# Multi-block network: gated delta attention, mixture-of-experts and RWKV mixing phases

A Trainium2 kernel in raw Bass, and a series of changes to it. Each change is traced through the code, then its result is given.

The kernel runs its phases one after another, and each phase opens a `Space` with its own buffers, semaphores and one instruction stream per engine. In `gdn_main` a software pipeline walks 16 sequences of 4 chunks; one step finishes the previous chunk, inverts a triangular matrix for the current chunk in levels 1 to 6, and prepares the chunk ahead. The tensor engine fills eight PSUM banks: W0 to W3 shared by many products in the order recorded in `uses`, and Y and Z banks for the levels. The Scalar and Vector engines drain the banks, and GPSIMD does elementwise work in SBUF. Per-bank `filled` and `drained` counts, together with the `made` semaphores, order most producers against their consumers.

## The inputs

The reference program's inputs, by name, type and shape:

~~~text
L0_attn_a_x: float32 [16, 512, 128]
L0_attn_a_Wq: float32 [128, 1024]
L0_attn_a_Wk: float32 [128, 1024]
L0_attn_a_Wv: float32 [128, 1024]
L0_attn_a_Wb: float32 [128, 8]
L0_attn_a_Wa: float32 [128, 8]
L0_attn_a_A_log: float32 [8]
L0_attn_a_dt_bias: float32 [8]
L0_attn_a_Wg: float32 [128, 1024]
L0_attn_a_o_norm_w: float32 [128]
L0_attn_a_Wo: float32 [1024, 128]
L0_attn_a_W_fc: float32 [128, 512]
L0_attn_a_W_proj: float32 [512, 128]
L0_attn_b_ln1_g: float32 [128]
L0_attn_b_ln1_b: float32 [128]
L0_attn_b_ln2_g: float32 [128]
L0_attn_b_ln2_b: float32 [128]
L0_attn_b_tm_mix_k: float32 [128]
L0_attn_b_tm_mix_v: float32 [128]
L0_attn_b_tm_mix_r: float32 [128]
L0_attn_b_time_decay: float32 [128]
L0_attn_b_time_first: float32 [128]
L0_attn_b_wk: float32 [128, 128]
L0_attn_b_wv: float32 [128, 128]
L0_attn_b_wr: float32 [128, 128]
L0_attn_b_wo: float32 [128, 128]
L0_attn_b_cm_mix_k: float32 [128]
L0_attn_b_cm_mix_r: float32 [128]
L0_attn_b_cwk: float32 [128, 512]
L0_attn_b_cwv: float32 [512, 128]
L0_attn_b_cwr: float32 [128, 128]
L0_ffn_Wg: float32 [128, 8]
L0_ffn_W1: float32 [8, 128, 512]
L0_ffn_b1: float32 [8, 512]
L0_ffn_W2: float32 [8, 512, 128]
L0_ffn_b2: float32 [8, 128]
~~~

## The kernel

This version passes the check below. Parts that the changes do not touch are left out, as marked.

~~~python
import numpy as np
import concourse.bass as bass
from concourse import mybir
from contextlib import ExitStack
F32 = mybir.dt.float32
I32 = mybir.dt.int32
ALU = mybir.AluOpType
ACT = mybir.ActivationFunctionType
AX = mybir.AxisListType
P = 128
B, S, D = 16, 512, 128
NT = B * S // P
TPB = S // P
H, DK = 8, 128
HG = 4
NG = H // HG
FF = 512
NF = FF // P
E = 8
CAP = 2 * B * S // E
SEG = E * B // P * S
LEVELS = 7
BITS = 30
def bc(ap, n):
    return ap.unsqueeze(2).to_broadcast([ap.shape[0], ap.shape[1], n])
# ... lines 26 to 36 left out
class Space:
    def __init__(self, nc, tag):
        self.nc, self.tag, self.ctx, self.sems = nc, tag, ExitStack(), []
# ... lines 40 to 47 left out
    def sb(self, name, shape, dt=F32):
        return self.ctx.enter_context(self.nc.sbuf_tensor(f"{self.tag}_{name}", shape, dt))
    def ps(self, name, shape=(P, 512)):
        return self.ctx.enter_context(self.nc.psum_tensor(f"{self.tag}_{name}", list(shape), F32))
    def sem(self, name):
        self.sems.append(self.nc.alloc_semaphore(f"{self.tag}_{name}"))
        return self.sems[-1]
# ... lines 55 to 62 left out
        def _(sp):
            sp.dma_start(M.X[:, :, :], I["x"].rearrange("b (t p) d -> p (b t) d", p=P)).then_inc(loaded, 16)
            sp.wait_ge(loaded, 16)
        @block.scalar
        def _(act):
            act.dma_start(M.ident[:, :], I["ident"]).then_inc(padded, 16)
            act.wait_ge(padded, 16)
        @block.vector
        def _(dve):
            nc.vector.memset(M.HT[:, :, 0:1], 0.0)
# ... lines 73 to 157 left out
        def _(act):
            for k in range(1 if eps2 is None else 2):
                act.wait_ge(var_ready, k + 1)
                nc.scalar.activation(root[:, :], tmp[:, :], ACT.Sqrt).then_inc(root_ready, 1)
            act.wait_ge(scale_ready, 1)
            with act.Fori(0, B // 2) as i:
                for p in range(2):
                    act.wait_ge(turned_ready, 2 * i + p + 1)
                    for j in range(TPB):
                        t = (2 * i + p) * TPB + j
                        last = nc.scalar.activation(stage[p][:, j, :], src[:, bass.ds(t, 1), :].rearrange("p a d -> p (a d)"),
                                                    ACT.Identity, bias=shift[:, bass.ds(t, 1)], scale=s12[:, bass.ds(t, 1)])
                    last.then_inc(staged, 1)
        @block.tensor
        def _(pe):
            pe.sem_inc(turned_ready, 2)
            with pe.Fori(0, B // 2) as i:
                for p in range(2):
                    pe.wait_ge(staged, 2 * i + p + 1)
                    pe.wait_ge(copied, 2 * i + p + 1)
                    for j in range(TPB):
                        last = nc.tensor.transpose(turned[p][:, j * P:(j + 1) * P], stage[p][:, j, :], M.ident[:, :])
                    last.then_inc(turned_ready, 1)
def gdn_gates(nc, M, I, T, alpha_dram):
    Q = NT * H // P
    with Space(nc, "gg") as s:
# ... lines 184 to 194 left out
        z_dram = nc.dram_tensor("gates_z_dram", [2, NT * H, P], F32, kind="Internal").ap()
        end_dram = nc.dram_tensor("gates_end_dram", [NT * H], F32, kind="Internal").ap()
# ... lines 197 to 230 left out
        def _(pe):
            pe.wait_ge(loaded, 64)
            with pe.Fori(0, B // 2) as i:
                for p in range(2):
                    pe.wait_ge(z_copied, 2 * i + p + 1)
                    nc.tensor.matmul(pz[p][:, :], wba[:, :], M.HT[:, bass.ds(2 * i + p, 1), 1:1 + S].rearrange("p a n -> p (a n)"),
                                     start=True, stop=True).then_inc(z_ready, 1)
            pe.wait_ge(act_ready, 3)
            for q in range(Q):
                nc.tensor.transpose(pt[0][:, q * P:(q + 1) * P], zb[:, q, :], M.ident[:, :])
            pe.wait_ge(g_ready, 1)
            for q in range(Q):
                last = nc.tensor.transpose(pt[1][:, q * P:(q + 1) * P], g_row[:, q, :], M.ident[:, :])
            last.then_inc(turned, 1)
        @block.scalar
        def _(act):
            act.wait_ge(z_in, 32)
            nc.scalar.activation(a_rate[:, :], a_rate[:, :], ACT.Exp).then_inc(act_ready, 1)
            nc.scalar.activation(small[:, :], flat(za), ACT.Abs, bias=dt_bias[:, :]).then_inc(chain, 1)
            act.wait_ge(chain, 1)
            nc.scalar.activation(small[:, :], small[:, :], ACT.Exp, scale=-1.0).then_inc(act_ready, 1)
            nc.scalar.activation(flat(zb), flat(zb), ACT.Sigmoid).then_inc(act_ready, 1)
            act.wait_ge(chain, 2)
            nc.scalar.activation(log[:, :], grown[:, :], ACT.Ln).then_inc(act_ready, 1)
            act.wait_ge(alpha_ready, 1)
            nc.scalar.activation(flat(za), log[:, :], ACT.Exp).then_inc(act_ready, 1)
        @block.vector
        def _(dve):
# ... lines 259 to 294 left out
def gdn_phase(nc, M, I):
    alpha_dram = nc.dram_tensor("alpha_dram", [NT * H, P], F32, kind="Internal").ap()
# ... lines 297 to 304 left out
def gdn_main(nc, M, I, T, alpha_dram):
    with Space(nc, "gd") as s:
# ... lines 307 to 310 left out
        mask_t = s.sb("mask_t", [P, LEVELS, P], I32)
        four_ident = s.sb("four_ident", [P, HG, P])
        eps_q = s.sb("eps_q", [P, 1])
        eps_1 = s.sb("eps_1", [P, 1])
        ht = s.sb("ht", [P, P])
        alpha = s.sb("alpha", [P, H * P])
        group = lambda name: [s.sb(f"{name}{g}", [P, HG, P]) for g in range(NG)]
        (q_s, q_t, k_t, decay, decay_b, neg_lt, inv, y_s, state, state_g, rhs, delta_d, o_t) = (group(n) for n in (
            "q_s", "q_t", "k_t", "decay", "decay_b", "neg_lt", "inv", "y_s", "state", "state_g", "rhs", "delta_d", "o_t"))
        sq_q, sq_k = o_t, delta_d
        delta = decay_b
        k_s, z_s, v_s, attn_t, inv_t, o = ([group(f"{n}{par}_") for par in range(2)] for n in (
            "k_s", "z_s", "v_s", "attn_t", "inv_t", "o"))
        end_decay = [s.sb(f"end_decay{par}", [P, NG, HG]) for par in range(2)]
        sum_sq, root, unit = (s.sb(n, [P, NG, 2, HG]) for n in ("sum_sq", "root", "unit"))
        o_sum, o_root, o_unit = (s.sb(n, [P, NG, HG]) for n in ("o_sum", "o_root", "o_unit"))
        LV = range(1, LEVELS)
        PREV, CUR, AHEAD = -1, 0, 1
        order = [("E", PREV), ("q", AHEAD), ("PD", PREV), ("dS", PREV), ("k", AHEAD), ("v", AHEAD), ("z", AHEAD),
                 ("KS", CUR), ("QS", CUR), ("k_t", AHEAD), ("o_t", PREV), ("q_t", AHEAD), ("KK", AHEAD),
                 ("L0", AHEAD), ("KQ", AHEAD)]
        role = dict(order)
        place, uses = {}, {f"W{n}": [] for n in range(4)}
        for i, (use, _) in enumerate(order):
            for g in range(NG):
                name = f"W{NG * (i % 2) + g}"
                place[use, g] = name, len(uses[name])
                uses[name].append((use, g))
        role["out"] = PREV
        place["out", 0] = "W2", len(uses["W2"])
        uses["W2"].append(("out", 0))
        for g in range(NG):
            uses[f"Y{g}"] = [(f"Y{l}", g) for l in LV]
            uses[f"Z{g}"] = [(f"Z{l}", g) for l in LV]
        bank = {n: s.ps(n) for n in uses}
        filled = {n: s.sem(f"filled_{n}") for n in uses}
        drained = {n: s.sem(f"drained_{n}") for n in uses}
        made = {n: s.sem(n) for n in ("ht_copied", "squares", "sums", "roots", "units", "k_unit", "q_unit", "inv_init",
                                      "state_decayed", "scanned", "decay_beta", "w_grown", "w_t0", "rhs_ready",
                                      "delta_decayed", "o_squares", "o_sums", "o_roots", "o_units",
                                      "o_gated", "o_normed")}
        loaded, prepared, alpha_in, wait_taken, copy_wait_taken = (
            s.sem(n) for n in ("loaded", "prepared", "alpha_in", "wait_taken", "copy_wait_taken"))
        block = s.block()
        flat = lambda x: x[:, :, :].rearrange("p h n -> p (h n)")
        hs = lambda g: slice(g * HG, (g + 1) * HG)
        LOW, HIGH = 0, 1
        def half(x, l, which):
            return x.rearrange("p h (a two s) -> p h a two s", two=2, s=1 << l)[:, :, :, which, :]
        def packed(ps, l):
            return ps.rearrange("p (h a s) -> p h a s", h=HG, s=1 << l)
        def shift(b, c, n):
            c += n
            return (b - 1, c + TPB) if c < 0 else (b + 1, c - TPB) if c >= TPB else (b, c)
        def past(use, g, b, c):
# ... lines 366 to 370 left out
            return len(uses[name]) * (TPB * b + c + 1) + at
        def bank_of(use, g):
            return f"{use[0]}{g}" if use[0] in "YZ" else place[use, g][0]
        def wait_full(eng, use, g, b, c):
            eng.wait_ge(filled[bank_of(use, g)], past(use, g, b, c) + 1)
        def wait_drained(eng, use, g, b, c):
            eng.wait_ge(drained[bank_of(use, g)], past(use, g, b, c) + 1)
        def wait_free(eng, use, g, b, c):
            n = past(use, g, b, c)
            if not (isinstance(n, int) and n == 0):
                eng.wait_ge(drained[bank_of(use, g)], n)
        def wait_made(eng, name, b, c, g):
            if name in ("rhs_ready", "state_decayed"):
                assert c > 0
                eng.wait_ge(made[name], NG * (TPB - 1) * b + NG * (c - 1) + g + 1)
            else:
                eng.wait_ge(made[name], NG * (TPB * b + c) + g + 1)
        def wait_grown(eng, b, c, l, g):
            eng.wait_ge(made["w_grown"], NG * (LEVELS - 1) * (TPB * b + c) + NG * l + g + 1)
        def per_token(table, b, c, g):
            return table[:, bass.ds(b * TPB + c, 1), hs(g)].rearrange("p a h -> p (a h)")
        def schedule(eng, step):
            def at(b, c, prev=True, cur=True, ahead=True):
                step(b, c, shift(b, c, -1) if prev else None, cur, shift(b, c, 1) if ahead else None)
            at(-1, TPB - 1, prev=False, cur=False)
            at(0, 0, prev=False)
            with eng.Fori(0, B - 1) as b:
                for c in range(1, TPB + 1):
                    at(*shift(b, c, 0))
            for c in range(1, TPB):
                at(B - 1, c, ahead=c + 1 < TPB)
            at(B, 0, cur=False, ahead=False)
        @block.sync
        def _(sp):
            for n, name in enumerate(("Wq", "Wk", "Wv", "Wg")):
                sp.dma_start(w_all[:, n, :], I[name]).then_inc(loaded, 16)
            sp.dma_start(wo[:, :, :], I["Wo"].rearrange("(h p) d -> p h d", p=P)).then_inc(loaded, 16)
            sp.dma_start(o_norm[:, :], I["o_norm_w"].rearrange("(p a) -> p a", a=1)).then_inc(loaded, 16)
            sp.dma_start(mask_w[:, :, :], I["mask_w"]).then_inc(loaded, 16)
            sp.dma_start(mask_t[:, :, :], I["mask_t"]).then_inc(loaded, 16)
            row = lambda t: alpha_dram[bass.ds(t * H, H), :].rearrange("h n -> (h n)").partition_broadcast(P)
            sp.dma_start(alpha[:, :], row(0)).then_inc(alpha_in, 16)
            with sp.Fori(1, NT) as t:
                sp.wait_ge(made["scanned"], NG * t)
                sp.dma_start(alpha[:, :], row(t)).then_inc(alpha_in, 16)
        @block.tensor
        def _(pe):
            def fill(use, g, b, c, product):
                wait_free(pe, use, g, b, c)
                for h in range(HG):
                    last = product(bank[bank_of(use, g)][:, h * P:(h + 1) * P], h)
                last.then_inc(filled[bank_of(use, g)], 1)
            def mm(lhsT, rhs_):
                return lambda out, h: nc.tensor.matmul(out, lhsT[:, h, :], rhs_[:, h, :], start=True, stop=True)
            def mm_half(lhsT, rhs_, l, which):
                return lambda out, h: nc.tensor.matmul(
                    out, lhsT[:, h, :], half(rhs_[:, :, :], l, which)[:, h, :, :], start=True, stop=True)
            def turn(x):
                return lambda out, h: nc.tensor.transpose(out, x[:, h, :], M.ident[:, :])
            def project(name, n, g, b, c):
                wait_free(pe, name, g, b, c)
                wait_made(pe, "ht_copied", b, c, NG - 1)
                nc.tensor.matmul(bank[bank_of(name, g)][:, :], ht[:, :], w_all[:, n, g * 512:(g + 1) * 512],
                                 start=True, stop=True).then_inc(filled[bank_of(name, g)], 1)
            def turn_k(g, b, c):
                wait_made(pe, "k_unit", b, c, g)
                fill("k_t", g, b, c, turn(k_s[c % 2][g]))
            def turn_q(g, b, c):
                wait_made(pe, "q_unit", b, c, g)
                fill("q_t", g, b, c, turn(q_s[g]))
            def keys_keys(g, b, c):
                wait_drained(pe, "k_t", g, b, c)
                fill("KK", g, b, c, mm(k_t[g], k_t[g]))
            def keys_queries(g, b, c):
                wait_drained(pe, "q_t", g, b, c)
                fill("KQ", g, b, c, mm(k_t[g], q_t[g]))
            def turn_l(g, b, c):
                wait_drained(pe, "KK", g, b, c)
                fill("L0", g, b, c, turn(neg_lt[g]))
            def keys_state(g, b, c):
                wait_drained(pe, "dS", g, *shift(b, c, -1))
                fill("KS", g, b, c, mm(k_t[g], state[g]))
            def queries_state(g, b, c):
                fill("QS", g, b, c, mm(q_t[g], state[g]))
# ... lines 455 to 468 left out
            def turn_o(g, b, c):
                wait_made(pe, "o_normed", b, c, g)
                fill("o_t", g, b, c, turn(o[c % 2][g]))
            def output(b, c):
                wait_free(pe, "out", 0, b, c)
                for g in range(NG):
                    for h in range(HG):
                        last = nc.tensor.matmul(bank[bank_of("out", 0)][:, 0:D], o_t[g][:, h, :], wo[:, g * HG + h, :],
                                                start=(g + h == 0), stop=(g == NG - 1 and h == HG - 1))
                last.then_inc(filled[bank_of("out", 0)], 1)
            def skip(use, g, b, c):
                wait_free(pe, use, g, b, c)
                pe.sem_inc(filled[bank_of(use, g)], 1)
            run = {"E": error, "PD": probs_delta, "dS": state_step, "KS": keys_state, "QS": queries_state, "o_t": turn_o,
                   "k_t": turn_k, "q_t": turn_q, "KK": keys_keys, "KQ": keys_queries, "L0": turn_l}
            for n, name in enumerate("qkvz"):
                run[name] = lambda g, b, c, name=name, n=n: project(name, n, g, b, c)
            def step(b, c, prev, cur, ahead):
                tiles = {PREV: prev, CUR: (b, c) if cur and c else None, AHEAD: ahead}
                def both(*names):
                    for use in names:
                        for g in range(NG):
                            one(use, g)
                def one(use, g):
                    tile = tiles[role[use]]
                    if tile:
                        run[use](g, *tile)
                    else:
                        skip(use, g, *shift(b, c, role[use]))
                def low(l):
                    if cur:
                        for g in range(NG):
                            wait_grown(pe, b, c, l - 1, g)
                            fill(f"Y{l}", g, b, c, mm(neg_lt[g], inv[g]))
                def high(l):
                    if cur:
                        for g in range(NG):
                            wt = inv_t[c % 2][g]
                            wait_drained(pe, f"Y{l}", g, b, c)
                            wait_free(pe, f"Z{l}", g, b, c)
                            if l == 1:
                                wait_made(pe, "w_t0", b, c, g)
                            if l < LEVELS - 1:
                                for h in range(HG):
                                    mm_half(wt, y_s[g], l, LOW)(bank[f"Z{g}"][:, h * 64:(h + 1) * 64], h)
                            for h in range(HG):
                                last = mm_half(y_s[g], wt, l, HIGH)(bank[f"Z{g}"][:, 256 + h * 64:256 + (h + 1) * 64], h)
                            last.then_inc(filled[f"Z{g}"], 1)
                both("E")
                low(1)
                both("q")
                high(1)
                both("PD")
                low(2)
                both("dS")
                high(2)
                both("k")
                low(3)
                both("v")
                high(3)
                both("z")
                low(4)
                both("KS")
                high(4)
                both("QS")
                low(5)
                both("k_t")
                high(5)
                both("o_t", "q_t")
                low(6)
                both("KK")
                high(6)
                both("L0", "KQ")
                if prev:
                    output(*prev)
                else:
                    skip("out", 0, *shift(b, c, PREV))
            pe.wait_ge(loaded, 16 * 8)
            pe.wait_ge(prepared, 3)
            schedule(pe, step)
        def passed(eng, use, g, b, c):
            wait_full(eng, use, g, b, c)
            eng.sem_inc(drained[bank_of(use, g)], 1)
        @block.scalar
        def _(act):
            def step(b, c, prev, cur, ahead):
                def copy_out(use, tile, dest, func=ACT.Copy):
                    for g in range(NG):
                        if tile:
                            wait_full(act, use, g, *tile)
                            nc.scalar.activation(flat(dest[g]), bank[bank_of(use, g)][:, :], func).then_inc(drained[bank_of(use, g)], 1)
                        else:
                            passed(act, use, g, *shift(b, c, role[use]))
                par, other = c % 2, (c + 1) % 2
                def level(l):
                    if cur:
                        for g in range(NG):
                            wait_full(act, f"Y{l}", g, b, c)
                            nc.scalar.activation(half(y_s[g][:, :, :], l, LOW), half(bank[f"Y{g}"][:, :].rearrange("p (h n) -> p h n", n=P), l, LOW),
                                                 ACT.Copy).then_inc(drained[f"Y{g}"], 1)
                level(1)
                copy_out("q", ahead, q_s, ACT.Silu)
                level(2)
                if prev:
                    for g in range(NG):
                        wait_full(act, "dS", g, *prev)
                copy_out("k", ahead, k_s[other], ACT.Silu)
                level(3)
                copy_out("v", ahead, v_s[other], ACT.Silu)
                if prev:
                    for g in range(NG):
                        wait_made(act, "o_gated", *prev, g)
                copy_out("z", ahead, z_s[other], ACT.Silu)
                level(4)
                for g in range(NG):
                    if prev:
                        wait_made(act, "o_sums", *prev, g)
                        nc.scalar.activation(o_root[:, g, :], o_sum[:, g, :], ACT.Sqrt, bias=eps_1[:, :], scale=1.0 / DK).then_inc(made["o_roots"], 1)
                for g in range(NG):
                    if ahead:
                        wait_made(act, "sums", *ahead, g)
                        nc.scalar.activation(root[:, g, 0, :], sum_sq[:, g, 0, :], ACT.Sqrt, bias=eps_q[:, :], scale=float(DK))
                        nc.scalar.activation(root[:, g, 1, :], sum_sq[:, g, 1, :], ACT.Sqrt, bias=eps_1[:, :]).then_inc(made["roots"], 1)
                for g in range(NG):
                    if ahead:
                        nc.scalar.activation(flat(inv_t[other][g]), flat(four_ident), ACT.Copy)
                level(5)
                copy_out("k_t", ahead, k_t)
                copy_out("o_t", prev, o_t)
                level(6)
                copy_out("q_t", ahead, q_t)
                for g in range(NG):
                    if ahead:
                        nc.scalar.activation(flat(inv[g]), flat(four_ident), ACT.Copy).then_inc(made["inv_init"], 1)
            act.wait_ge(prepared, 3)
            schedule(act, step)
        @block.gpsimd
        def _(pool):
            tt = nc.gpsimd.tensor_tensor
            def stage(b, c, cur):
                if cur:
                    wait_full(pool, "z", NG - 1, *cur)
                pool.sem_inc(copy_wait_taken, 1)
                nc.gpsimd.tensor_copy(ht[:, :], M.HT[:, bass.ds(b, 1), c * P + 1:c * P + 1 + P].rearrange("p a n -> p (a n)")).then_inc(made["ht_copied"], NG)
            def decays(b, c):
                for g in range(NG):
                    wait_made(pool, "scanned", b, c, g)
                    pool.sem_inc(copy_wait_taken, 1)
                    nc.gpsimd.tensor_copy(end_decay[c % 2][:, g, :].unsqueeze(2), decay[g][:, :, P - 1:P])
                    tt(decay_b[g][:, :, :], decay[g][:, :, :], bc(per_token(T.minus_beta, b, c, g), P), ALU.mult).then_inc(made["decay_beta"], 1)
            def decay_delta(g, b, c):
                wait_drained(pool, "E", g, b, c)
                tt(delta_d[g][:, :, :], delta[g][:, :, :], bc(end_decay[c % 2][:, g, :], P), ALU.mult).then_inc(made["delta_decayed"], 1)
            def step(b, c, prev, cur, ahead):
                if ahead:
                    stage(*ahead, (b, c) if cur else None)
                if prev:
                    for g in range(NG):
                        decay_delta(g, *prev)
                if ahead:
                    for g in range(NG):
                        wait_drained(pool, "q", g, *ahead)
                        tt(sq_q[g][:, :, :], q_s[g][:, :, :], q_s[g][:, :, :], ALU.mult)
                for g in range(NG):
                    if prev:
                        pc = prev[1]
                        wait_drained(pool, "PD", g, *prev)
                        tt(rhs[g][:, :, :], o[pc % 2][g][:, :, :], o[pc % 2][g][:, :, :], ALU.mult).then_inc(made["o_squares"], 1)
                if ahead:
                    for g in range(NG):
                        wait_drained(pool, "k", g, *ahead)
                        k = k_s[ahead[1] % 2][g]
                        tt(sq_k[g][:, :, :], k[:, :, :], k[:, :, :], ALU.mult).then_inc(made["squares"], 1)
                for g in range(NG):
                    if prev:
                        wait_drained(pool, "z", g, *prev)
                        tt(o[pc % 2][g][:, :, :], z_s[pc % 2][g][:, :, :], o[pc % 2][g][:, :, :], ALU.mult).then_inc(made["o_gated"], 1)
                if ahead:
                    decays(*ahead)
                if cur and c:
                    for g in range(NG):
                        wait_drained(pool, "dS", g, *prev)
                        tt(state_g[g][:, :, :], state[g][:, :, :], bc(per_token(T.end, b, c, g), P), ALU.mult).then_inc(made["state_decayed"], 1)
                if ahead:
                    for g in range(NG):
                        wait_made(pool, "units", *ahead, g)
                        tt(q_s[g][:, :, :], q_s[g][:, :, :], bc(unit[:, g, 0, :], P), ALU.mult).then_inc(made["q_unit"], 1)
            for h in range(HG):
                last = nc.gpsimd.tensor_copy(four_ident[:, h, :], M.ident[:, :])
# ... lines 658 to 664 left out
        def _(dve):
# ... lines 666 to 671 left out
            def take(use, g, b, c, dest, make):
                wait_full(dve, use, g, b, c)
                make(dest[:, :, :], view(use, g)).then_inc(drained[bank_of(use, g)], 1)
            def scale_by(table, b, c, g):
                return lambda out, x: tt(out, x, bc(per_token(table, b, c, g), P), ALU.mult)
            def scan(g, b, c):
                dve.wait_ge(alpha_in, 16 * (b * TPB + c) + 16)
                nc.vector.tensor_tensor_scan(flat(decay[g]), alpha[:, g * 512:(g + 1) * 512], flat(four_ident),
                                             0.0, ALU.mult, ALU.add).then_inc(made["scanned"], 1)
            def sums(g, b, c):
                wait_made(dve, "squares", b, c, g)
                nc.vector.tensor_reduce(sum_sq[:, g, 0, :], sq_q[g][:, :, :], AX.X, ALU.add)
                nc.vector.tensor_reduce(sum_sq[:, g, 1, :], sq_k[g][:, :, :], AX.X, ALU.add).then_inc(made["sums"], 1)
            def unit_k(g, b, c):
                wait_made(dve, "roots", b, c, g)
                nc.vector.reciprocal(unit[:, g, :, :], root[:, g, :, :]).then_inc(made["units"], 1)
                wait_made(dve, "units", b, c, g)
                k = k_s[c % 2][g]
                tt(k[:, :, :], k[:, :, :], bc(unit[:, g, 1, :], P), ALU.mult).then_inc(made["k_unit"], 1)
            def mask_keys(g, b, c):
                wait_made(dve, "decay_beta", b, c, g)
                take("KK", g, b, c, neg_lt[g], lambda out, x: tt(out, x, decay_b[g][:, :, :], ALU.mult))
            def mask_queries(g, b, c):
                wait_made(dve, "scanned", b, c, g)
                take("KQ", g, b, c, attn_t[c % 2][g], lambda out, x: tt(out, x, decay[g][:, :, :], ALU.mult))
            def level_0_t(g, b, c):
                wait_made(dve, "inv_init", b, c, g)
                wait_drained(dve, "KK", g, b, c)
                put(inv_t[c % 2][g], HIGH, mask_t, 0, half(neg_lt[g][:, :, :], 0, HIGH)).then_inc(made["w_t0"], 1)
            def level_0(g, b, c):
                wait_full(dve, "L0", g, b, c)
                put(inv[g], LOW, mask_w, 0, half(view("L0", g), 0, LOW)).then_inc(made["w_grown"], 1)
                wait_grown(dve, b, c, 0, g)
                dve.sem_inc(drained[bank_of("L0", g)], 1)
            def delta_out(g, b, c):
                take("E", g, b, c, delta[g], scale_by(T.beta, b, c, g))
            def rhs_from(g, b, c):
                wait_made(dve, "o_sums", *shift(b, c, -1), g)
                take("KS", g, b, c, rhs[g], scale_by(T.g, b, c, g))
            def rhs_whole(g, b, c):
                wait_drained(dve, "KS", g, b, c)
                tt(rhs[g][:, :, :], v_s[c % 2][g][:, :, :], rhs[g][:, :, :], ALU.subtract).then_inc(made["rhs_ready"], 1)
            def o_from_state(g, b, c):
                take("QS", g, b, c, o[c % 2][g], scale_by(T.g, b, c, g))
            def o_whole(g, b, c):
                here = o[c % 2][g]
                if c:
                    wait_drained(dve, "QS", g, b, c)
                    take("PD", g, b, c, here, lambda out, x: tt(out, x, out, ALU.add))
                else:
                    take("PD", g, b, c, here, lambda out, x: nc.vector.tensor_copy(out, x))
            def state_next(g, b, c):
                if c:
                    wait_made(dve, "state_decayed", b, c, g)
                    take("dS", g, b, c, state[g], lambda out, x: tt(out, x, state_g[g][:, :, :], ALU.add))
                else:
                    take("dS", g, b, c, state[g], lambda out, x: nc.vector.tensor_copy(out, x))
            def o_sums(g, b, c):
                wait_made(dve, "o_squares", b, c, g)
                nc.vector.tensor_reduce(o_sum[:, g, :], rhs[g][:, :, :], AX.X, ALU.add).then_inc(made["o_sums"], 1)
            def o_normed(g, b, c):
                wait_made(dve, "o_roots", b, c, g)
                nc.vector.reciprocal(o_unit[:, g, :], o_root[:, g, :]).then_inc(made["o_units"], 1)
                wait_made(dve, "o_units", b, c, g)
                wait_made(dve, "o_gated", b, c, g)
                o_now = o[c % 2][g][:, :, :]
                tt(o_now, o_now, bc(o_unit[:, g, :], P), ALU.mult).then_inc(made["o_normed"], 1)
            def step(b, c, prev, cur, ahead):
                tiles = {PREV: prev, CUR: (b, c) if cur and c else None, AHEAD: ahead}
                def both(task, which, use=None):
                    for g in range(NG):
                        if tiles[which]:
                            task(g, *tiles[which])
                        elif use:
                            passed(dve, use, g, *shift(b, c, which))
                def level(l):
                    if cur:
                        for g in range(NG):
                            wait_full(dve, f"Z{l}", g, b, c)
                            if l < LEVELS - 1:
                                put(inv[g], LOW, mask_w, l, packed(bank[f"Z{g}"][:, 0:256], l)).then_inc(made["w_grown"], 1)
                            put(inv_t[c % 2][g], HIGH, mask_t, l, packed(bank[f"Z{g}"][:, 256:512], l)).then_inc(drained[f"Z{g}"], 1)
                both(delta_out, PREV, "E")
                both(scan, AHEAD)
                level(1)
                both(o_whole, PREV, "PD")
                level(2)
                both(state_next, PREV, "dS")
                level(3)
                both(o_sums, PREV)
                both(sums, AHEAD)
                level(4)
                both(rhs_from, CUR, "KS")
                both(unit_k, AHEAD)
                both(o_from_state, CUR, "QS")
                both(o_normed, PREV)
                level(5)
                both(rhs_whole, CUR)
                both(mask_keys, AHEAD, "KK")
                level(6)
                both(level_0_t, AHEAD)
                both(level_0, AHEAD, "L0")
                both(mask_queries, AHEAD, "KQ")
                if prev:
                    pb, pc = prev
                    wait_full(dve, "out", 0, pb, pc)
                    x1 = M.X1[:, bass.ds(pb * TPB + pc, 1), :].rearrange("p a d -> p (a d)")
                    tt(x1, bank[bank_of("out", 0)][:, 0:D], x1, ALU.add).then_inc(drained[bank_of("out", 0)], 1)
                else:
                    passed(dve, "out", 0, *shift(b, c, PREV))
            dve.wait_ge(loaded, 16 * 8)
            nc.vector.memset(eps_q[:, :], float(DK) * 1e-6)
            nc.vector.memset(eps_1[:, :], 1e-6)
            nc.vector.tensor_scalar(flat(wo), flat(wo), o_norm[:, :], None, ALU.mult).then_inc(prepared, 1)
            dve.wait_ge(prepared, 3)
            schedule(dve, step)
# ... lines 788 to 801 left out
        def _(sp):
            sp.dma_start(win[:, :], w_in).then_inc(w_loaded, 16)
            sp.dma_start(wout[:, :, :], w_out.rearrange("(f p) d -> p f d", p=P)).then_inc(w_loaded, 16)
        @block.tensor
        def _(pe):
            pe.wait_ge(w_loaded, 32)
            def lift(b, p):
                for f in range(NF):
                    pe.wait_ge(relu_ready, NF * b + f + 1)
                    nc.tensor.matmul(up[f][:, :], win[:, f * P:(f + 1) * P], M.HT[:, bass.ds(b, 1), 1:1 + S].rearrange("p a n -> p (a n)"),
                                     start=True, stop=True).then_inc(up_ready, 1)
            def lower(b, p):
                pe.wait_ge(hid_ready, NF * (b + 1) + 1)
                pe.wait_ge(res_ready, b + 1)
                for j in range(TPB):
                    for f in range(NF):
                        last = nc.tensor.matmul(down[:, j * P:(j + 1) * P], hid[p][:, f, j * P:(j + 1) * P], wout[:, f, :],
                                                start=(f == 0), stop=(f == NF - 1))
                last.then_inc(down_ready, 1)
            in_pairs(pe, lift, lower)
        @block.scalar
        def _(act):
            act.sem_inc(relu_ready, NF)
            with act.Fori(0, B) as b:
                for f in range(NF):
                    act.wait_ge(up_ready, NF * b + f + 1)
                    act.wait_ge(hid_ready, NF * b + 1)
                    nc.scalar.activation(act_buf[:, f, :], up[f][:, :], ACT.Relu).then_inc(relu_ready, 1)
# ... lines 830 to 847 left out
def moe_phase(nc, M, I, tag):
    with Space(nc, tag) as g:
        gate_tok = g.sb("gate_tok", [P, TPB, E, B])
        gate_dram = nc.dram_tensor(tag + "_gate_dram", [P, S], F32, kind="Internal").ap()
# ... lines 852 to 855 left out
        with Space(nc, tag + "r") as s:
# ... lines 857 to 874 left out
            logit_dram = nc.dram_tensor(tag + "_logit_dram", [E, NT * P], F32, kind="Internal").ap()
# ... lines 876 to 902 left out
            def _(pool):
                pool.dma_start(w1[:, :, :], I["W1"].rearrange("e d f -> d e f")).then_inc(w_loaded, 16)
                pool.dma_start(w2[:, :, :, :], I["W2"].rearrange("e (f p) d -> p e f d", p=P)).then_inc(w_loaded, 16)
                pool.dma_start(b1[:, :, :], I["b1"]).then_inc(w_loaded, 16)
                pool.dma_start(b2[:, :], I["b2"]).then_inc(w_loaded, 16)
                pool.wait_ge(w_loaded, 64)
            @block.scalar
            def _(act):
                act.wait_ge(score_in, 16)
                nc.scalar.activation(rank[:, :], score[:, :], ACT.Abs).then_inc(expo_ready, 1)
                act.wait_ge(expo_ready, 1)
                nc.scalar.activation(expo[:, :], rank[:, :], ACT.Exp, scale=-1.0).then_inc(expo_ready, 1)
# ... lines 915 to 982 left out
        with Space(nc, tag + "x") as s:
# ... lines 984 to 992 left out
            PER = E + 1
            @block.sync
            def _(sp):
                with sp.Fori(0, B) as b:
                    sp.wait_ge(bias_ready, b + 1)
                    sp.dma_start(gate_now[:, :], gate_view[:, bass.ds(b, 1), :].rearrange("e b n -> e (b n)")).then_inc(now_ready, 16)
# ... lines 999 to 1025 left out
            def _(act):
                act.sem_inc(hid_ready, NF)
                with act.Fori(0, B) as b:
                    for e in range(E):
                        for f in range(NF):
                            act.wait_ge(up_ready, E * NF * b + NF * e + f + 1)
                            act.wait_ge(down_ready, E * b + max(e - 1, 0) + 1)
                            nc.scalar.activation(hid[e % 2][:, f, :], up[f][:, :], ACT.Gelu, bias=b1[:, e, f:f + 1]).then_inc(hid_ready, 1)
# ... lines 1034 to 1051 left out
def rwkv_mix_phase(nc, M, I, V):
    with Space(nc, "tm") as s:
# ... lines 1054 to 1080 left out
        END_LINKS = 7
        @block.sync
        def _(sp):
            for n, name in enumerate(("wk", "wv", "wr")):
                sp.dma_start(w_raw[n][:, :], I[name]).then_inc(loaded, 16)
            sp.dma_start(wo[:, :], I["wo"]).then_inc(loaded, 16)
# ... lines 1087 to 1109 left out
        def _(act):
# ... lines 1111 to 1113 left out
            def take(b, p):
                act.wait_ge(fa_ready, b + 1)
                act.wait_ge(kvr_ready, 3 * b + 1)
                nc.scalar.activation(ks[p][:, :], kvr[0][:, :], ACT.Copy).then_inc(k_ready, 1)
                act.wait_ge(kvr_ready, 3 * b + 2)
                nc.scalar.activation(vs[p][:, :], kvr[1][:, :], ACT.Copy).then_inc(v_ready, 1)
                act.wait_ge(kvr_ready, 3 * b + 3)
                nc.scalar.activation(rs[p][:, :], kvr[2][:, :], ACT.Exp, scale=-1.0).then_inc(r_ready, 1)
# ... lines 1122 to 1130 left out
        def _(pool):
            def arguments(b, p):
                pool.wait_ge(top_ready, b + 1)
                nc.gpsimd.tensor_tensor(p_keep[p][:, :], peak[p][:, 0:S], top[p][:, :], ALU.subtract)
                nc.gpsimd.tensor_tensor(p_new[p][:, :], ks[p][:, :], top[p][:, :], ALU.subtract).then_inc(args2_ready, 1)
            def with_v(b, p):
                pool.wait_ge(exps_ready, 4 * b + 2)
                pool.wait_ge(v_ready, b + 2)
                nc.gpsimd.tensor_tensor(ev[p][:, :], e_new[p][:, :], vs[p][:, :], ALU.mult).then_inc(ev_ready, 1)
                pool.wait_ge(exps_ready, 4 * b + 4)
                nc.gpsimd.tensor_tensor(fv[p][:, :], f_new[p][:, :], vs[p][:, :], ALU.mult).then_inc(fv_ready, 1)
                pool.wait_ge(fa_ready, b + 3)
                pool.wait_ge(att_ready, b + 1)
                nc.gpsimd.tensor_tensor(y[p][:, :], fa[p][:, :], inverse[p][:, :], ALU.mult).then_inc(y_ready, 1)
            pool.sem_inc(y_ready, 2)
            in_pairs(pool, arguments, with_v)
# ... lines 1147 to 1231 left out
        def _(sp):
            sp.dma_start(cwk[:, :], I["cwk"]).then_inc(loaded, 16)
            sp.dma_start(cwv[:, :, :], I["cwv"].rearrange("(f p) d -> p f d", p=P)).then_inc(loaded, 16)
            sp.dma_start(cwr[:, :], I["cwr"]).then_inc(loaded, 16)
# ... lines 1236 to 1259 left out
        def _(pool):
            with pool.Fori(0, B) as b:
                pool.wait_ge(mixed_ready, 2 * b + 1)
                nc.gpsimd.tensor_tensor(change[:, :], M.HT[:, bass.ds(b, 1), 1:1 + S].rearrange("p a n -> p (a n)"),
                                        M.HT[:, bass.ds(b, 1), 0:S].rearrange("p a n -> p (a n)"), ALU.subtract).then_inc(change_ready, 1)
        @block.scalar
        def _(act):
            act.sem_inc(relu_ready, NF)
            act.sem_inc(rr_ready, 1)
            def make(b, p):
                for f in range(NF):
                    act.wait_ge(up_ready, NF * b + f + 1)
                    act.wait_ge(hid_ready, NF * b + 1)
                    nc.scalar.activation(relu[:, f, :], up[f][:, :], ACT.Relu).then_inc(relu_ready, 1)
                act.wait_ge(r_ready, b + 2)
                act.wait_ge(added, b + 1)
                nc.scalar.activation(rr[p][:, :], rps[:, :], ACT.Sigmoid).then_inc(rr_ready, 1)
            in_pairs(act, make, None)
# ... lines 1278 to 1315 left out
            def _(sp):
                for name in names[:-1]:
                    sp.dma_start(V(name), I[name].rearrange("(p a) -> p a", a=1)).then_inc(loaded, 16)
                sp.wait_ge(loaded, 16 * (len(names) - 1))
# ... lines 1320 to 1329 left out
def build(nc, I, out):
    with Space(nc, "m") as s:
        class M:
            X1 = s.sb("X1", [P, NT, D])
            HT = s.sb("HT", [P, B, 1 + S])
# ... lines 1335 to 1349 left out
            def _(sp):
                sp.dma_start(out.rearrange("b (t p) d -> p (b t) d", p=P), M.X[:, :, :]).then_inc(stored, 16)
                sp.wait_ge(stored, 16)
def _constants():
# ... lines 1354 to 1361 left out
    return {
# ... lines 1363 to 1365 left out
        "bit_int": np.tile(bits.astype(np.int32), (P, 1)),
        "bit_val": np.tile(bits.astype(np.float32), (P, 1)),
# ... lines 1368 to 1370 left out
def kernel(**inputs):
# ... lines 1372 to 1378 left out
    data["A_log_rows"] = np.tile(data.pop("A_log"), P // H)[:, None]
    data["dt_bias_rows"] = np.tile(data.pop("dt_bias"), P // H)[:, None]
# ... lines 1381 to 1388 left out
    for n, a in data.items():
        arrays[f"in_{n}"] = np.ascontiguousarray(a)
        aps[n] = nc.dram_tensor(f"in_{n}", a.shape, mybir.dt.from_np(a.dtype), kind="ExternalInput").ap()
    out = nc.dram_tensor("out_x", (B, S, D), F32, kind="ExternalOutput").ap()
# ... lines 1393 to 1396 left out
~~~

## The check

Each version is built for the chip and then run in the instruction-level simulator with its race detector on. The run must end, and the outputs must be finite and agree with the reference within bounds. A version can fail by a data race (a PSUM bank conflict among them), a semaphore race, a deadlock, NaN or inf, wrong values, a read of memory that it has not written, or a refusal by the build. The simulator fills memory that was never written with NaN and refuses most reads of bytes that still belong to an earlier tile.

## Change 1, to the kernel above

~~~diff
--- before.py
+++ after.py
@@ -327,7 +327,7 @@
         LV = range(1, LEVELS)
         PREV, CUR, AHEAD = -1, 0, 1
         order = [("E", PREV), ("q", AHEAD), ("PD", PREV), ("dS", PREV), ("k", AHEAD), ("v", AHEAD), ("z", AHEAD),
-                 ("KS", CUR), ("QS", CUR), ("k_t", AHEAD), ("o_t", PREV), ("q_t", AHEAD), ("KK", AHEAD),
+                 ("KS", CUR), ("QS", CUR), ("o_t", PREV), ("k_t", AHEAD), ("q_t", AHEAD), ("KK", AHEAD),
                  ("L0", AHEAD), ("KQ", AHEAD)]
         role = dict(order)
         place, uses = {}, {f"W{n}": [] for n in range(4)}
@@ -415,10 +415,10 @@
                 sp.dma_start(alpha[:, :], row(t)).then_inc(alpha_in, 16)
         @block.tensor
         def _(pe):
-            def fill(use, g, b, c, product):
+            def fill(use, g, b, c, product, cols=P):
                 wait_free(pe, use, g, b, c)
                 for h in range(HG):
-                    last = product(bank[bank_of(use, g)][:, h * P:(h + 1) * P], h)
+                    last = product(bank[bank_of(use, g)][:, h * cols:(h + 1) * cols], h)
                 last.then_inc(filled[bank_of(use, g)], 1)
             def mm(lhsT, rhs_):
                 return lambda out, h: nc.tensor.matmul(out, lhsT[:, h, :], rhs_[:, h, :], start=True, stop=True)
@@ -499,7 +499,7 @@
                     if cur:
                         for g in range(NG):
                             wait_grown(pe, b, c, l - 1, g)
-                            fill(f"Y{l}", g, b, c, mm(neg_lt[g], inv[g]))
+                            fill(f"Y{l}", g, b, c, mm_half(neg_lt[g], inv[g], l, LOW), P // 2)
                 def high(l):
                     if cur:
                         for g in range(NG):
@@ -564,7 +564,7 @@
                     if cur:
                         for g in range(NG):
                             wait_full(act, f"Y{l}", g, b, c)
-                            nc.scalar.activation(half(y_s[g][:, :, :], l, LOW), half(bank[f"Y{g}"][:, :].rearrange("p (h n) -> p h n", n=P), l, LOW),
+                            nc.scalar.activation(half(y_s[g][:, :, :], l, LOW), packed(bank[f"Y{g}"][:, 0:256], l),
                                                  ACT.Copy).then_inc(drained[f"Y{g}"], 1)
                 level(1)
                 copy_out("q", ahead, q_s, ACT.Silu)
@@ -589,17 +589,15 @@
                         wait_made(act, "sums", *ahead, g)
                         nc.scalar.activation(root[:, g, 0, :], sum_sq[:, g, 0, :], ACT.Sqrt, bias=eps_q[:, :], scale=float(DK))
                         nc.scalar.activation(root[:, g, 1, :], sum_sq[:, g, 1, :], ACT.Sqrt, bias=eps_1[:, :]).then_inc(made["roots"], 1)
-                for g in range(NG):
-                    if ahead:
-                        nc.scalar.activation(flat(inv_t[other][g]), flat(four_ident), ACT.Copy)
                 level(5)
+                copy_out("o_t", prev, o_t)
                 copy_out("k_t", ahead, k_t)
-                copy_out("o_t", prev, o_t)
                 level(6)
                 copy_out("q_t", ahead, q_t)
                 for g in range(NG):
                     if ahead:
-                        nc.scalar.activation(flat(inv[g]), flat(four_ident), ACT.Copy).then_inc(made["inv_init"], 1)
+                        nc.scalar.activation(flat(inv[g]), flat(four_ident), ACT.Copy)
+                        nc.scalar.activation(flat(inv_t[other][g]), flat(four_ident), ACT.Copy).then_inc(made["inv_init"], 1)
             act.wait_ge(prepared, 3)
             schedule(act, step)
         @block.gpsimd
@@ -708,7 +706,6 @@
             def rhs_from(g, b, c):
                 wait_made(dve, "o_sums", *shift(b, c, -1), g)
                 take("KS", g, b, c, rhs[g], scale_by(T.g, b, c, g))
-            def rhs_whole(g, b, c):
                 wait_drained(dve, "KS", g, b, c)
                 tt(rhs[g][:, :, :], v_s[c % 2][g][:, :, :], rhs[g][:, :, :], ALU.subtract).then_inc(made["rhs_ready"], 1)
             def o_from_state(g, b, c):
@@ -763,12 +760,11 @@
                 level(4)
                 both(rhs_from, CUR, "KS")
                 both(unit_k, AHEAD)
+                both(o_normed, PREV)
                 both(o_from_state, CUR, "QS")
-                both(o_normed, PREV)
                 level(5)
-                both(rhs_whole, CUR)
+                level(6)
                 both(mask_keys, AHEAD, "KK")
-                level(6)
                 both(level_0_t, AHEAD)
                 both(level_0, AHEAD, "L0")
                 both(mask_queries, AHEAD, "KQ")
~~~

The change swaps `o_t` and `k_t` in the bank order, packs the `Y` products into 64 columns per head, merges `rhs_whole` into `rhs_from`, and reorders `inv_t`, `o_normed` and `mask_keys` work. Two things are to be checked: whether each `W` bank is filled and drained in the order `uses` counts without a circular wait, and whether `low` and `level` agree on the `Y` layout.

`order` puts `("o_t", PREV)` at index 9 and `("k_t", AHEAD)` at index 10. W2 and W3 then hold q, dS, v, KS, o_t, q_t, L0 (and `out` on W2); W0 and W1 hold E, PD, k, z, QS, k_t, KK, KQ. The tensor engine issues QS, k_t, o_t, q_t, KK, which follows both lists.

k_t needs QS drained by `o_from_state`, behind `o_normed`, whose `o_roots` and `o_gated` do not wait on k_t. o_t needs KS drained and `o_normed`; the Scalar engine drains o_t, then k_t. The Vector engine's `level(6)` needs `high(6)`, which follows KK, and KK needs k_t drained, not `mask_keys`. `rhs_from` now raises `rhs_ready` itself. The `inv_t` copy now carries `inv_init`, for which `level_0_t` waits before it writes that buffer. No circle closes.

In `low`, `P // 2` sends head h to columns 64h to 64h+63, holding the product for `inv`'s LOW columns in (a, s) order. `packed(bank[f"Y{g}"][:, 0:256], l)` cuts the same 256 columns into four heads of 64 in (a, s) order, matching the LOW half of `y_s`. Both sides agree.

Verdict: it passes the check.

Result: the version passed the check.

## Change 2, on top of change 1

~~~diff
--- before.py
+++ after.py
@@ -532,9 +532,9 @@
                 high(4)
                 both("QS")
                 low(5)
-                both("k_t")
+                both("o_t", "k_t")
                 high(5)
-                both("o_t", "q_t")
+                both("q_t")
                 low(6)
                 both("KK")
                 high(6)
~~~

The change makes the tensor engine issue `o_t` ahead of `k_t` and before `high(5)`, leaving `q_t` alone after `high(5)`. Two things are to be checked: whether the `o_normed` wait in `turn_o` can be met without anything the tensor engine issues later, and whether fills of each `W` bank still follow the order recorded in `uses`.

`turn_o` waits for `o_normed`, which the Vector engine raises after `level(4)`, `rhs_from` and `unit_k`. `level(4)` needs `high(4)`, and `rhs_from` needs KS filled; both are issued before `low(5)`. `unit_k` needs `roots` and `o_normed` needs `o_roots`; the Scalar engine raises both after its `level(4)`, which needs `low(4)`, and after `sums` and `o_sums`, which the Vector engine raises ahead of its own `level(4)`. `o_gated` comes from GPSIMD, behind drains of E, q, PD and k in this step, the z fill of the step before and the z drain of two steps before. So the wait in `turn_o` needs nothing issued after o_t.

W2 and W3 record q, dS, v, KS, o_t, q_t, L0; the tensor engine now issues KS, then o_t, then q_t. W0 and W1 record QS, k_t, KK, and are filled in that order too. `high(5)` needs Y5 drained, which the Scalar engine's `level(5)` does ahead of `copy_out("o_t", prev, o_t)`. q_t then needs that o_t drain, and the o_t fill is already issued. Every fill keeps its recorded place.

Verdict: it passes the check.

Result: the version passed the check.

## Change 3, to the kernel above

~~~diff
--- before.py
+++ after.py
@@ -599,7 +599,8 @@
                 copy_out("q_t", ahead, q_t)
                 for g in range(NG):
                     if ahead:
-                        nc.scalar.activation(flat(inv[g]), flat(four_ident), ACT.Copy).then_inc(made["inv_init"], 1)
+                        nc.scalar.activation(flat(inv[g]), flat(four_ident), ACT.Copy)
+                        nc.scalar.activation(flat(inv_t[other][g]), flat(four_ident), ACT.Copy).then_inc(made["inv_init"], 1)
             act.wait_ge(prepared, 3)
             schedule(act, step)
         @block.gpsimd
~~~

The change adds a second identity copy into `inv_t[other]` after the copy into `inv`, and moves the `inv_init` increment onto it. Two things are to be checked: whether no engine reads or writes `inv_t[other]` between its two identity copies, and whether `inv_init` still rises once per group, after both `inv` and `inv_t` hold the identity.

`other` is `(c + 1) % 2`. `high` reads `inv_t[c % 2][g]` and the Vector engine's `level` writes it, so both use the opposite buffer. E, PD and dS of the previous chunk are issued before `low(4)`, whose fill the Scalar engine awaits in `level(4)` ahead of the first copy; the TensorE page of the Trainium skill has matmuls complete in program order. `level_0_t` does write `inv_t[other]`, but only after `inv_init`.

The two copies are also ordered in the first step, where `cur` and `prev` are absent. k_t (index 9) and q_t (index 11) share W2 and W3, so the q_t fill waits for the k_t drain, raised by a Scalar copy behind the first `inv_t` copies. The Scalar engine awaits that fill before the second copy.

`inv_init` is raised by one instruction per group, two per chunk, which matches `NG * (TPB * b + c) + g + 1`. That instruction follows the `inv` copy on a queue the PSUM page calls strict FIFO, so both buffers hold the identity.

Verdict: it passes the check.

Result: the version passed the check.

## Change 4, to the kernel above

~~~diff
--- before.py
+++ after.py
@@ -564,7 +564,7 @@
                     if cur:
                         for g in range(NG):
                             wait_full(act, f"Y{l}", g, b, c)
-                            nc.scalar.activation(half(y_s[g][:, :, :], l, LOW), half(bank[f"Y{g}"][:, :].rearrange("p (h n) -> p h n", n=P), l, LOW),
+                            nc.scalar.activation(half(y_s[g][:, :, :], l, LOW), packed(bank[f"Y{g}"][:, 0:256], l),
                                                  ACT.Copy).then_inc(drained[f"Y{g}"], 1)
                 level(1)
                 copy_out("q", ahead, q_s, ACT.Silu)
~~~

The change makes the scalar engine's `level` read columns 0 to 255 of each `Y` bank through `packed` instead of the `LOW` half of all 512. Two things are to be checked: whether the layout `low` writes into `Y` places each head's `LOW` columns where `packed` reads them, and whether the source shape matches the `LOW` half of `y_s`.

`low` calls `fill(f"Y{l}", g, b, c, mm(neg_lt[g], inv[g]))`, and `fill` writes head h to columns `h * P:(h + 1) * P`. The bank holds 512 columns: head 0 in 0 to 127, head 1 in 128 to 255, heads 2 and 3 in 256 to 511, each with LOW and HIGH columns interleaved in runs of `1 << l`.

`packed` cuts columns 0 to 255 into four heads of 64. Its shape, 4 heads by 64/s runs by s, equals that of the LOW half of `y_s`, so the build accepts it, and every column read has been written. The contents differ: destination heads 0 and 1 receive columns 0 to 63 and 64 to 127 of head 0, and heads 2 and 3 receive the two halves of head 1. At level 1 with s = 2, column 4 of head 0 in `y_s` receives Y column 2, a HIGH column. Products of heads 2 and 3 are never read.

`high` multiplies this `y_s` into Z, and the Vector engine puts Z into `inv` and `inv_t`. The inverses, and the output built on them, are wrong.

Verdict: it gives wrong values.

Result: the version gave wrong values.

~~~text
output 0 (16, 512, 128): relative error 6.734e-01 (under 2e-2 is asked for); farthest at (12, 111, 15): -2253.654296875 for 3017.55517578125
~~~

## Change 5, on top of change 2

~~~diff
--- before.py
+++ after.py
@@ -564,7 +564,7 @@
                     if cur:
                         for g in range(NG):
                             wait_full(act, f"Y{l}", g, b, c)
-                            nc.scalar.activation(half(y_s[g][:, :, :], l, LOW), packed(bank[f"Y{g}"][:, 0:256], l),
+                            nc.scalar.activation(half(y_s[g][:, :, :], l, LOW), half(bank[f"Y{g}"][:, :].rearrange("p (h n) -> p h n", n=P), l, LOW),
                                                  ACT.Copy).then_inc(drained[f"Y{g}"], 1)
                 level(1)
                 copy_out("q", ahead, q_s, ACT.Silu)
~~~

The change makes the scalar engine's `level` read the `LOW` half of a 128-column-per-head view of each `Y` bank instead of the `packed` first 256 columns. Two things are to be checked: whether every `Y` column read has been written by `low`, and whether each head and column lands at its own place in `y_s`.

In the version it starts from, `low` passes `mm_half(neg_lt[g], inv[g], l, LOW)` with `P // 2` to `fill`. Head h fills columns 64h to 64h+63, so four heads cover columns 0 to 255. Banks Y0 and Y1 carry only the uses Y1 to Y6, all issued by this line, so no printed line writes columns 256 to 511.

The Scalar engine's `level` now views all 512 columns as four heads of 128 and takes the LOW half of each. At level 1, with s = 2, head 2 starts at columns 256, 257, 260, 261 and head 3 at 384. Of the 256 columns read, 128 lie above column 255. The first step with `cur`, chunk (0, 0), reaches this on Y0 at its first `level(1)`, after `wait_full`; the wait is met, but those columns hold nothing.

The placement is a second fault: head 0 would take columns out of heads 0 and 1 as packed, and head 1 out of heads 2 and 3. It is not met first, because the same instruction already reads unwritten columns.

Verdict: it reads memory that it has not written, or goes out of bounds.

Result: the version read memory that it had not written, or went out of bounds.

~~~text
RuntimeError: Attempt to read data for psum tensor gd_Y0 (id: 11) accessed memory that's partially uninitialized
~~~
